# A change to a kernel

A Trainium2 kernel in raw Bass. Each change is traced through the code before it is run; then its result is given, and at the end why.

## The inputs

From the reference program:

~~~python
kernel_name = 'mk_gnn_preln_d1_gnn_r8_cac31f'
_drawn_inputs = setup_inputs
def setup_inputs(seed: int=0):
    np.random.seed(seed)
    _w = jnp.asarray
    def _rec_inputs():
        import jax
        import jax.numpy as jnp
        _gk = jax.random.key(seed)
        x = -0.0003713 + 1 * jax.random.normal(jax.random.fold_in(_gk, 1), (6250, 128), jnp.float32)
        _s = jax.random.randint(jax.random.fold_in(_gk, 2), (50000,), 0, 6250, jnp.int32)
        _d = jax.random.randint(jax.random.fold_in(_gk, 3), (50000,), 0, 6250, jnp.int32)
        _loop = jnp.arange(6250, dtype=jnp.int32)
        src = jnp.concatenate([_s, _d, _loop])
        dst = jnp.concatenate([_d, _s, _loop])
        _o = jnp.argsort(dst, stable=True)
        src = src[_o]
        dst = dst[_o]
        edge_type_8 = jax.random.randint(jax.random.fold_in(_gk, 12), (106250,), 0, 8, jnp.int32)
        return (x, src, dst, edge_type_8)
    x, src, dst, edge_type_8 = _rec_inputs()
    def _L0_gnn_setup():
        import jax, jax.numpy as jnp
        import numpy as np
        N_NODES = 12500
        N_EDGES = 75000
        DIM = 128
        NUM_RELS = 8
        key = jax.random.key(seed)
        k_x, k_ei, k_et, k_w, k_root = jax.random.split(key, 5)
        x = jax.random.normal(k_x, (N_NODES, DIM), dtype=jnp.float32)
        edge_index = jax.random.randint(k_ei, (2, N_EDGES), 0, N_NODES, dtype=jnp.int64)
        edge_type = jax.random.randint(k_et, (N_EDGES,), 0, NUM_RELS, dtype=jnp.int64)
        W = jax.random.normal(k_w, (NUM_RELS, DIM, DIM), dtype=jnp.float32) * 0.05
        W_root = jax.random.normal(k_root, (DIM, DIM), dtype=jnp.float32) * 0.05
        bias = jnp.zeros((DIM,), dtype=jnp.float32)
        return {'x': x, 'W': W, 'W_root': W_root, 'bias': bias, 'edge_index': edge_index, 'edge_type': edge_type}
    _L0_gnn_all = _L0_gnn_setup()
    _L0_gnn_in = {k: v for k, v in _L0_gnn_all.items() if k in ('W', 'W_root', 'bias')}
    del _L0_gnn_all
    return {'x': x, 'src': src, 'dst': dst, 'edge_type_8': edge_type_8, 'L0_gnn_W': _L0_gnn_in['W'], 'L0_gnn_W_root': _L0_gnn_in['W_root'], 'L0_gnn_bias': _L0_gnn_in['bias']}
def setup_inputs(seed=0):
    import zlib
    import numpy as np
    out = dict(_drawn_inputs(seed))
    spreads = {'L0_gnn_bias': (0.0, 0.1)}
    factors = {}
    for name, (base, spread) in spreads.items():
        noise = np.random.default_rng([zlib.crc32(name.encode()), seed]).standard_normal(out[name].shape)
        drawn = base * np.exp(spread * noise) if base else spread * noise
        out[name] = jnp.asarray(drawn.astype(out[name].dtype))
    for name, factor in factors.items():
        out[name] = (out[name] * factor).astype(out[name].dtype)
    return out
~~~

## The kernel

This version passes the check below. Parts that the changes do not touch are left out, as marked.

~~~python
from contextlib import ExitStack
from math import ceil, floor, sqrt
import numpy as np
import concourse.bass as bass
from concourse import mybir
P = 128
F = 128
R = 8
N = 6250
E = 106250
WHOLE = 48
SPARE = 5
RAW = P + SPARE
TILES = WHOLE + ceil((E - WHOLE * P) / RAW)
GT = 3
GROUPS = 5
IT = GT * GROUPS
BLK = 116
ITERS = ceil(TILES / IT)
BLOCKS = ceil(N / BLK)
LAG = 2
GALL = ceil(TILES / GT)
ENDG = (ITERS - 1) * GROUPS
LASTB = range(BLOCKS - LAG - 1, BLOCKS)
ENDB = LASTB[0] - 1
ENDI = ITERS - 2
EARLY = ENDI * GROUPS
LASTN = N - (BLOCKS - 1) * BLK
LC = N // P
REST = N - P * LC
REST_CUTS = (0, REST // 16 * 16, REST)
NORM_CUTS = [0, 4] + list(range(10, 47, 6)) + [LC + 1]
NORM_STEPS = len(NORM_CUTS) - 1
LOADS = 6
CH = BLOCKS // LOADS
BLK_CUTS = (0, BLK // 16 * 16, BLK)
# ... lines 37 to 39 left out
RC = 126
RG = RC // GT
CHUNKS = ceil(TILES / RC)
ROWS_L = TILES - (CHUNKS - 1) * RC
PAD_DST = N
PAD_TYPE = 31
# ... lines 46 to 51 stand in the diff
    a, b = j * NODES_PER_TILE, (j + 1) * NODES_PER_TILE
# ... lines 53 to 66 stand in the diff
STATICS = LAG + 5
ZERO_CUTS = [0, 3200, 4800, 6400, 8000, 2 * R * (SPAN + WINN)]
ZERO_STEPS = len(ZERO_CUTS) - 1
H_STORES = 16 * (NORM_STEPS + len(REST_CUTS) - 1)
NODE_BITS = 13
NOWHERE = 1023
HOLE = float(NOWHERE << NODE_BITS)
LOOPS = 16
SLOTS = 32
ABOVE = 4096.0
LOOP_FLAG = 1024.0
PARTS = ((0, 1), (1, 2), (3, 2), (5, 2))
# ... lines 79 to 83 left out
def rgcn(nc, x, src, dst, etype, w, w_root, bias, out):
    f32, bf16, i32 = mybir.dt.float32, mybir.dt.bfloat16, mybir.dt.int32
    ALU, ACT, AX = mybir.AluOpType, mybir.ActivationFunctionType, mybir.AxisListType
    table = nc.dram_tensor("h_table", [N, F], f32, kind="Internal").ap()
    sums = nc.dram_tensor("segment_sums", [TRASH + P, VW], f32, kind="Internal").ap()
    with ExitStack() as ctx:
        def sb(name, shape, dt=f32):
            return ctx.enter_context(nc.sbuf_tensor(name, shape, dt))
        def pb(name, shape, dt=f32):
            return ctx.enter_context(nc.psum_tensor(name, shape, dt))
        def sem(name):
            return ctx.enter_context(nc.semaphore(name))
        x_all = sb("x_all", [P, BLOCKS, F])
# ... lines 97 to 109 left out
        e_rows_i = sb("e_rows_i", [RC, 3, CHUNKS, RAW + 1], i32)
# ... lines 111 to 127 left out
        top = sb("top", [RC, CHUNKS, SLOTS])
        words_i = sb("words_i", [P, 2 * RC], i32)
        key_i = sb("key_i", [P, 2 * RC], i32)
        src_i = sb("src_i", [P, CHUNKS * RC], i32)
        key_f = sb("key_f", [P, CHUNKS * RC])
        loop_key = sb("loop_key", [GT * SLOTS, CHUNKS * RG])
# ... lines 134 to 143 stand in the diff
        own_part = sb("own_part", [P, R, BLK])
        cnt_row = sb("cnt_row", [1, R, BLK])
# ... lines 146 to 155 stand in the diff
        ident = sb("ident", [P, P])
        ones = sb("ones", [P, P])
        ones_bf = sb("ones_bf", [P, P], bf16)
        flags_bf = sb("flags_bf", [GT * SLOTS, P], bf16)
        iota = sb("iota", [P, WIN])
# ... lines 161 to 183 left out
        g_x = sb("g_x", [P, F])
        g_out = sb("g_out", [P, F])
# ... lines 186 to 188 left out
        g_eq = sb("g_eq", [P, P])
        g_low = sb("g_low", [P, P])
        g_before = sb("g_before", [P, P])
        g_col = sb("g_col", [P, 3])
        g_row = sb("g_row", [P, 1])
# ... lines 194 to 201 stand in the diff
        edges_in = [sem("src_in"), sem("dst_in"), sem("type_in")]
        x_in = [sem(f"x_in{c}") for c in range(NORM_STEPS)]
        pads, ident_made, iota_made, laps_made, low_made, rows_made = (
            sem("pads"), sem("ident_made"), sem("iota_made"), sem("laps_made"), sem("low_made"), sem("rows_made"))
        eps_made, ones_made, zeros_made, ring_cleared, top_made = (
            sem("eps_made"), sem("ones_made"), sem("zeros_made"), sem("ring_cleared"), sem("top_made"))
        table_loaded = sem("table_loaded")
        stats_done, aggr_done, std_ready, rstd_done, norm_ready = (
            sem("stats_done"), sem("aggr_done"), sem("std_ready"), sem("rstd_done"), sem("norm_ready"))
        h_ready, h_stored = sem("h_ready"), sem("h_stored")
        t_stats_done, t_aggr_done, t_std_ready, t_rstd_done, t_norm_ready, t_h_ready = (
            sem("t_stats_done"), sem("t_aggr_done"), sem("t_std_ready"), sem("t_rstd_done"), sem("t_norm_ready"), sem("t_h_ready"))
        h_blocks_in, x_blocks_in = sem("h_blocks_in"), sem("x_blocks_in")
        src0_f, dst_conv, type_conv, src_conv = sem("src0_f"), sem("dst_conv"), sem("type_conv"), sem("src_conv")
        src0_T, heads_ready, base_T, laps_T = sem("src0_T"), sem("heads_ready"), sem("base_T"), sem("laps_T")
        src0_i, base_ready, minus_base_ready = sem("src0_i"), sem("base_ready"), sem("minus_base_ready")
        laps_ready, at_ready, near_step = sem("laps_ready"), sem("at_ready"), sem("near_step")
        off_step, prep_step = sem("off_step"), sem("prep_step")
        word_low = sem("word_low")
        words_full, words_T, words_sb, key_i_ready, src_ready, key_ready = (
            sem("words_full"), sem("words_T"), sem("words_sb"), sem("key_i_ready"), sem("src_ready"), sem("key_ready"))
        top_full, loops_T, loop_key_ready = sem("top_full"), sem("loops_T"), sem("loop_key_ready")
        idx_ready, onehot_ready, loophot_ready = sem("idx_ready"), sem("onehot_ready"), sem("loophot_ready")
        gathered = [sem(f"gathered{j}") for j in range(2 * IT)]
        group_summed, group_added = sem("group_summed"), sem("group_added")
        passed = sem("passed")
        fold_done, summed, cnt_taken, slot_clear = sem("fold_done"), sem("summed"), sem("cnt_taken"), sem("slot_clear")
        own_h, own_T, own_sb, own_part_made, blk_made = (
# ... lines 230 to 236 stand in the diff
        g_idx_ready, g_gathered, g_keys, g_spread = sem("g_idx_ready"), sem("g_gathered"), sem("g_keys"), sem("g_spread")
        g_eq_ready, g_summed, g_put_ready, g_put_written = (
            sem("g_eq_ready"), sem("g_summed"), sem("g_put_ready"), sem("g_put_written"))
        g_in, g_sums_in, g_means, g_T = sem("g_in"), sem("g_sums_in"), sem("g_means"), sem("g_T")
        g_own, g_own_T, g_own_sb, g_means_sb, g_z, g_y, g_stored = (
            sem("g_own"), sem("g_own_T"), sem("g_own_sb"), sem("g_means_sb"), sem("g_z"), sem("g_y"), sem("g_stored"))
        block = ctx.enter_context(nc.Block())
        def static(i, value=0):
            return isinstance(i, int) and i == value
        def tiles_in(i, q):
            return GT if not isinstance(i, int) else max(0, min(GT, TILES - i * IT - q * GT))
        def block_of(i, lag):
            return i - lag if not isinstance(i, int) or 0 <= i - lag < BLOCKS else None
        def slot_at(i):
            return IT if isinstance(i, int) and i in (1, 3) else 0
        def uses_of(i):
            return (i // 2 + 1) if isinstance(i, int) and i < AHEAD - 1 else i - 1
        def from_x(i, q):
            return isinstance(i, int) and i * GROUPS + q < XG
        def part_at(i, q, step_i, step_q):
# ... lines 257 to 264 stand in the diff
            for i in range(0, STATICS):
                iteration(i)
            before_loop()
            with eng.Fori(STATICS, ENDI) as i:
                iteration(i)
            end()
# ... lines 271 to 278 stand in the diff
        badT = acc_flat[0:1, 1024:1025]
        heads_of = ident[0:RC, 0:RC].rearrange("p (g j) -> p g j", j=GT)
        @block.sync
        def _(sp):
            def rows_of(v, t, rows, chunks, w, step=RAW):
                ap = [[step, rows], [1, w]] if chunks is None else [[step, rows], [RC * step, chunks], [1, w]]
                return bass.AP(v.tensor, start_of(t), ap)
            def chunks(a, v):
                w, done = RAW + (a == 1), edges_in[a]
                sp.dma_start(e_rows_i[0:WHOLE, a, 0, 0:w], rows_of(v, 0, WHOLE, None, w, P)).then_inc(done, 16)
                sp.dma_start(e_rows_i[WHOLE:RC, a, 0, 0:w], rows_of(v, WHOLE, RC - WHOLE, None, w)).then_inc(done, 16)
                sp.dma_start(e_rows_i[:, a, 1:CHUNKS - 1, 0:w], rows_of(v, RC, RC, CHUNKS - 2, w)).then_inc(done, 16)
                sp.dma_start(e_rows_i[0:ROWS_L - 1, a, CHUNKS - 1, 0:w],
                             rows_of(v, RC * (CHUNKS - 1), ROWS_L - 1, None, w)).then_inc(done, 16)
                sp.dma_start(e_rows_i[ROWS_L - 1:ROWS_L, a, CHUNKS - 1, 0:EDGES_L],
                             rows_of(v, TILES - 1, 1, None, EDGES_L)).then_inc(done, 16)
            x_rows = x[0:P * LC, :].rearrange("(p c) f -> p c f", c=LC)
            table_rows = table[0:P * LC, :].rearrange("(p c) f -> p c f", c=LC)
            def load_x(k):
                at = slice(NORM_CUTS[k], min(NORM_CUTS[k + 1], LC))
                sp.dma_start(x_all[:, at, :], x_rows[:, at, :]).then_inc(x_in[k], 16)
                if k == NORM_STEPS - 1:
                    for a, e in zip(REST_CUTS[:-1], REST_CUTS[1:]):
                        sp.dma_start(x_all[a:e, LC, :], x[P * LC + a:P * LC + e, :]).then_inc(x_in[k], 16)
# ... lines 303 to 313 left out
            for k in range(NORM_STEPS):
                at = slice(NORM_CUTS[k], min(NORM_CUTS[k + 1], LC))
                sp.wait_ge(h_ready, NORM_CUTS[k + 1])
                sp.dma_start(table_rows[:, at, :], h_all[:, at, :]).then_inc(h_stored, 16)
# ... lines 318 to 371 left out
        def _(pool):
# ... lines 373 to 393 left out
            def first_gathers(i):
                for j in range(IT):
# ... lines 396 to 403 left out
                    slot, t = slot_at(i) + j, i * IT + j
# ... lines 405 to 444 left out
        def _(act):
# ... lines 446 to 448 left out
            def deviations(k):
                at = slice(NORM_CUTS[k], NORM_CUTS[k + 1])
                act.wait_ge(aggr_done, k + 1)
                nc.scalar.activation(std[:, at], mv[:, at, 1], ACT.Sqrt, bias=eps[:, :]).then_inc(std_ready, 1)
            def tile_deviations(q):
                at = slice(q * GT, (q + 1) * GT)
# ... lines 455 to 460 left out
            for k in range(NORM_STEPS):
# ... lines 462 to 477 left out
                for c in range(NORM_CUTS[k], NORM_CUTS[k + 1]):
                    nc.scalar.activation(h_all[:, c, :], x_all[:, c, :], ACT.Relu, bias=nmr[:, c:c + 1],
                                         scale=rstd[:, c:c + 1]).then_inc(h_ready, 1)
# ... lines 481 to 494 left out
            def tile_h(q):
                act.wait_ge(t_norm_ready, q + 1)
                for t in range(q * GT, (q + 1) * GT):
                    nc.scalar.activation(hg[:, t, :], hg[:, t, :], ACT.Relu, bias=t_nmr[:, t:t + 1],
                                         scale=t_rstd[:, t:t + 1]).then_inc(t_h_ready, 1)
# ... lines 500 to 544 left out
            def iteration(i):
                b = block_of(i, LAG)
                slot = slot_of(b) if b is not None else None
# ... lines 548 to 577 left out
            def end():
                b1, b2, b3 = LASTB
# ... lines 580 to 596 left out
            with act.If(general):
                def block_h(b, n):
# ... lines 599 to 607 left out
                    for r in range(R):
                        at = (r % (R // 2)) * BLK
# ... lines 610 to 615 left out
        def _(dve):
# ... lines 617 to 627 left out
            def moments(k):
                dve.wait_ge(x_in[k], 16 * (len(REST_CUTS) if k == NORM_STEPS - 1 else 1))
                for c in range(NORM_CUTS[k], NORM_CUTS[k + 1]):
                    last = nc.vector.bn_stats(stats[:, c, :], x_all[:, c, :])
# ... lines 632 to 635 left out
                for c in range(NORM_CUTS[k], NORM_CUTS[k + 1]):
                    last = nc.vector.bn_aggr(mv[:, c, :], stats[:, c, :])
                last.then_inc(aggr_done, 1)
            def scales(k):
                at = slice(NORM_CUTS[k], NORM_CUTS[k + 1])
# ... lines 641 to 645 left out
            def tile_moments(q):
                for t in range(q * GT, (q + 1) * GT):
                    dve.wait_ge(gathered[t], 16)
                    last = nc.vector.bn_stats(t_stats[:, t, :], hg[:, t, :])
                last.then_inc(t_stats_done, 1)
                dve.wait_ge(t_stats_done, q + 1)
                for t in range(q * GT, (q + 1) * GT):
                    last = nc.vector.bn_aggr(t_mv[:, t, :], t_stats[:, t, :])
                last.then_inc(t_aggr_done, 1)
            def tile_scales(q):
                at = slice(q * GT, (q + 1) * GT)
# ... lines 657 to 684 left out
            steps = [0]
# ... lines 686 to 717 left out
            def spare_into_hole(part, k):
# ... lines 719 to 723 left out
                last = nc.vector.tensor_tensor(words[:, 0:n, 0:P], words[:, 0:n, 0:P], fill[:, k % 2, 0:n, :], ALU.add)
# ... lines 725 to 729 left out
            def loop_tops(part):
# ... lines 731 to 738 left out
                for k in range(n):
                    last = nc.vector.max(out=top[:, c0 + k, 8:LOOPS], in_=loop_rest[:, k, :])
                last.then_inc(top_full, 1)
# ... lines 742 to 755 left out
            def loop_keys(part):
                c0, n = PARTS[part]
                dve.wait_ge(loops_T, part + 1)
                nc.vector.tensor_scalar(loop_key[:, c0 * RG:(c0 + n) * RG], loopsT[:, 0:n * RG],
                                        -1.0, ABOVE, ALU.mult, ALU.add).then_inc(loop_key_ready, 1)
# ... lines 761 to 766 left out
            def loops_differ(part):
                c0, n = PARTS[part]
                checked(nc.vector.scalar_tensor_tensor(out=unequal[:, 0:n, :], in0=e_rows[:, 0, c0:c0 + n, 0:RAW], scalar=HOLE,
                                                       in1=dst_of[:, c0:c0 + n, 0:RAW], op0=ALU.add, op1=ALU.subtract))
                checks_done()
                checked(nc.vector.tensor_tensor(unequal[:, 0:n, :], unequal[:, 0:n, :], ends[:, 0:n, :], ALU.mult))
                checks_done()
            def extremes(part):
                c0, n = PARTS[part]
# ... lines 776 to 781 stand in the diff
                    clear_ring(k)
                if k == 5:
                    group_heads()
                if k == 7:
                    group_bases()
# ... lines 787 to 805 left out
            def windows_in_ring():
                dve.wait_ge(low_made, 1)
                dve.wait_ge(base_ready, 1)
                nc.vector.tensor_tensor(dev[:, :], base[:, 0:GALL], low[:, 0:GALL], ALU.subtract).then_inc(near_step, 1)
                dve.wait_ge(near_step, 1)
                nc.vector.tensor_scalar(near[:, :], dev[:, :], 0.0, float(LIVE * BLK - WINN), ALU.max,
                                        ALU.min).then_inc(near_step, 1)
                dve.wait_ge(near_step, 2)
                nc.vector.tensor_scalar(near[:, EARLY:], near[:, EARLY:], float(BLK), None, ALU.max).then_inc(near_step, 1)
                dve.wait_ge(near_step, 3)
                nc.vector.tensor_tensor(near[:, :], near[:, :], low[:, 0:GALL], ALU.add).then_inc(near_step, 1)
                dve.wait_ge(laps_made, 1)
                dve.wait_ge(near_step, 4)
# ... lines 819 to 846 stand in the diff
                    dve.wait_ge(group_added, g)
                dve.wait_ge(group_summed, g + 1)
                nc.vector.tensor_tensor(ring[:, :, :, at], ring[:, :, :, at],
                                        acc[:, q, :, :].rearrange("p a (r n) -> p a r n", r=R),
                                        ALU.add).then_inc(group_added, 1)
            def finish_sums(b, groups):
                dve.wait_ge(group_added, groups)
                def fold():
                    k = b // RING
                    nc.vector.tensor_tensor(ring[:, :, :, 0:WINN], ring[:, :, :, 0:WINN], ring[:, :, :, SPAN:],
                                            ALU.add).then_inc(fold_done, 1)
                    dve.wait_ge(fold_done, 2 * k + 1)
                    if isinstance(b, int) and b + RING >= BLOCKS:
                        return
                    nc.vector.memset(ring[:, :, :, SPAN:], 0.0).then_inc(fold_done, 1)
                    dve.wait_ge(fold_done, 2 * k + 2)
                    settled(dve)
                if not isinstance(b, int):
                    with dve.If((b % RING) == 0):
                        fold()
                elif b % RING == 0:
                    fold()
                dve.sem_inc(summed, 1)
# ... lines 870 to 939 stand in the diff
                        tile_scales(g + 1)
                    if static(i):
                        if q == 0:
# ... lines 943 to 953 stand in the diff
                        run_ends(part_at(i, q, 0, 0))
                    if part_at(i, q, 0, 1) is not None:
                        ranks_and_words(part_at(i, q, 0, 1))
                    if part_at(i, q, 0, 2) is not None:
                        loops_differ(part_at(i, q, 0, 2))
                    if part_at(i, q, 0, 3) is not None:
                        spare_into_hole(part_at(i, q, 0, 3), 0)
                        spare_into_hole(part_at(i, q, 0, 3), 1)
                    if part_at(i, q, 0, 4) is not None:
# ... lines 963 to 978 left out
            def check_order():
                cols, c1 = [], 4 * len(PARTS)
# ... lines 981 to 1008 left out
                for values, op, limit in ((dev[:, :], ALU.max, LIVE * BLK - WINN + 0.5), (dev[:, :], ALU.min, -0.5),
                                          (dev[:, EARLY:], ALU.min, BLK - 0.5), (base[:, 0:1], ALU.max, 0.5)):
                    c = len(cols)
                    checked(nc.vector.tensor_reduce(ext[:, c:c + 1], values, AX.X, op))
                    cols.append((limit, ALU.is_gt if op == ALU.max else ALU.is_lt))
                assert len(cols) == CHECKS
                checks_done()
                for c, (limit, cmp) in enumerate(cols):
                    last = nc.vector.tensor_scalar(bad[:, c:c + 1], ext[:, c:c + 1], limit, None, cmp)
                checked(last)
                checks_done()
# ... lines 1020 to 1084 stand in the diff
            with dve.If(general):
                def chained(ins, k):
                    ins.then_inc(g_step, 1)
                    dve.wait_ge(g_step, k)
                    settled(dve)
                chained(nc.vector.memset(g_h[:, F:VW], 0.0), 1)
                chained(nc.vector.memset(g_h[:, F:F + 1], 1.0), 2)
                dve.wait_ge(g_const, 3)
                TILE_STEPS = 6
                def edge_tile(t):
# ... lines 1095 to 1108 left out
                    nc.vector.tensor_scalar(g_key[:, :], ones[:, :], key, None, ALU.mult).then_inc(g_keys, 1)
                    dve.wait_ge(g_spread, t + 1)
                    nc.vector.tensor_scalar(g_eq[:, :], fin[:, 0, 0:P], key, None, ALU.is_equal).then_inc(g_eq_ready, 1)
# ... lines 1112 to 1118 left out
                    nc.vector.scalar_tensor_tensor(out=g_put[:, :], in0=g_col[:, 1:2], scalar=g_col[:, 2:3],
                                                   in1=g_row[:, :], op0=ALU.mult, op1=ALU.add).then_inc(g_put_written, 1)
# ... lines 1121 to 1123 left out
                    nc.vector.tensor_copy(g_v[:, :], fin[:, 1, 0:VW]).then_inc(g_put_ready, 1)
# ... lines 1125 to 1128 left out
                def block_means(b, n, first_step):
# ... lines 1130 to 1134 left out
                    for r in range(R):
                        last = nc.vector.tensor_scalar(g_s[0:n, r, 0:F], g_s[0:n, r, 0:F], g_c[0:n, r:r + 1], None, ALU.mult)
# ... lines 1137 to 1139 left out
                    nc.vector.tensor_tensor(g_out[0:n, :], zp[0:n, 0:F], g_x[0:n, :], ALU.add).then_inc(g_y, 1)
# ... lines 1141 to 1145 left out
        def _(pe):
# ... lines 1147 to 1155 left out
            def word_transposes(part):
                c0, n = PARTS[part]
                pe.wait_ge(words_full, part + 1)
                for k in range(n):
                    last = nc.tensor.transpose(wordsT[:, k * RC:(k + 1) * RC], words[:, k, 0:P], ident[0:RC, 0:RC])
                last.then_inc(words_T, 1)
            def loop_transposes(part):
# ... lines 1163 to 1165 left out
                for k in range(n):
                    for j in range(GT):
                        last = nc.tensor.matmul(loopsT[j * SLOTS:(j + 1) * SLOTS, k * RG:(k + 1) * RG],
                                                top[:, c0 + k, :], heads_of[:, :, j], start=True, stop=True,
                                                tile_position=(0, j * SLOTS))
                last.then_inc(loops_T, 1)
# ... lines 1172 to 1177 left out
            def count_laps():
                pe.wait_ge(laps_ready, 1)
                nc.tensor.matmul(lapsT, ones[:, 0:1], laps[:, :], start=True, stop=True).then_inc(laps_T, 1)
            def sums_of(i, q, n):
                g = i * GROUPS + q
# ... lines 1183 to 1201 stand in the diff
                nc.tensor.matmul(acc[:, q, 1, :], flags_bf[:, :], loophot[:, q, :],
                                 start=False, stop=True, skip_group_check=True).then_inc(group_summed, 1)
# ... lines 1204 to 1210 stand in the diff
                pe.wait_ge(own_sb, b + 1)
                settled(pe)
                for r in range(R):
                    last = nc.tensor.transpose(cntT[:, r:r + 1], cnt_row[:, r, :], ident[0:1, 0:1])
                last.then_inc(cnt_T, 1)
# ... lines 1216 to 1226 stand in the diff
                                            start=True, stop=True)
                if done is not None:
                    last.then_inc(done, 1)
            def root(n, first_one):
                nc.tensor.matmul(zp[0:n, 0:F], hT[:, 0:n], wr_sb[:, :], start=first_one, stop=False)
                return nc.tensor.matmul(zp[0:n, 0:F], ones[0:1, 0:n], bias_sb[:, :], start=False, stop=True)
            def root_of(b):
                pe.wait_ge(cnt_sb, b + 1)
                root(BLK, True).then_inc(z_root, 1)
            def iteration(i):
                b, done = block_of(i, LAG), block_of(i, LAG + 1)
                for q in range(GROUPS):
# ... lines 1239 to 1247 left out
                    if static(i, 2) and q == 0:
                        pe.wait_ge(at_ready, 1)
# ... lines 1250 to 1262 left out
                    if part_at(i, q, 1, 1) is not None:
                        pe.wait_ge(group_added, i * GROUPS + q - 2)
                        word_transposes(part_at(i, q, 1, 1))
                    if part_at(i, q, 1, 3) is not None:
                        pe.wait_ge(group_added, i * GROUPS + q - 2)
# ... lines 1268 to 1270 left out
            def end():
                b1, b2, b3 = LASTB
# ... lines 1273 to 1308 left out
            with pe.If(general):
# ... lines 1310 to 1315 left out
                def block_out(b, n):
# ... lines 1317 to 1319 left out
                    for r in range(R):
                        at = (r % (R // 2)) * BLK
                        last = nc.tensor.transpose(fin[:, r // (R // 2), at:at + n], g_s[0:n, r, 0:F], ident[0:n, 0:n])
# ... lines 1323 to 1345 left out
~~~

## The check

Each version is built for the chip and then run in the instruction-level simulator with its race detector on. The run must end, and the outputs must be finite and agree with the reference within bounds. A version can fail by a data race, a semaphore race, a deadlock, NaN or inf, wrong values, a read of memory that it has not written, or a refusal by the build. The simulator fills memory that was never written with NaN and refuses most reads of bytes that still belong to an earlier tile. The race detector takes semaphore waits and drains, with what follows from them, as order. Queue order serves between TensorE's matmuls and transposes, except in the row-tile case below; on another engine it does not order a compute instruction's write after an earlier compute instruction's read, whatever the distance. It also counts as data races, when nothing orders them, two engines on one PSUM bank and 32-partition quadrant, reads included; two matmuls from different row tiles of one tiling mode into one bank and quadrant; and two Pool instructions in which different Q7 cores both read or both write the same 16 partitions, the cores being counted from each operand's start partition. A wait on an engine's compute instruction covers its earlier compute instructions. Most reads of SBUF or PSUM bytes last written under another tensor's name are refused, padding included.

## Change 1, to the kernel above

~~~diff
--- before.py
+++ after.py
@@ -46,6 +46,9 @@
 EPS = 1e-5
 NODES_PER_TILE = N * RAW / E
 FLAT = 6.0
+HOT = 24
+HOT_STEP = 4
+PLACES = 8
 def start_of(t):
     return t * P if t <= WHOLE else WHOLE * P + (t - WHOLE) * RAW
 def window(j):
@@ -53,14 +56,12 @@
     spread = lambda nodes: FLAT * sqrt(nodes * N / E)
     return max(0, floor(a - spread(a))), ceil(b + 1 + spread(b))
 EDGES_L = E - start_of(TILES - 1)
-WINDOWS = [window(j) for j in range(GT)]
-WINN = WINDOWS[-1][1]
+WINDOWS = [(max(a, j * HOT_STEP), min(b, j * HOT_STEP + HOT)) for j, (a, b) in enumerate(map(window, range(GT)))]
+WINN = (GT - 1) * HOT_STEP + HOT
 WIN = WINN * R
-OHW = max(b - a for a, b in WINDOWS) * R
 SPAN = RING * BLK
 TRASH = ceil(BLOCKS * SEG / P) * P
 INV_STEPS = 3
-ADDS = R + 1
 VW = F + 4
 XG = 8
 AHEAD = LAG + 3
@@ -134,10 +135,10 @@
         base = sb("base", [P, CHUNKS * RG])
         near = sb("near", [P, GALL])
         laps = sb("laps", [P, GALL])
-        at_i = sb("at_i", [1, GALL], i32)
+        at_i = sb("at_i", [1, ITERS, PLACES], i32)
         idx = sb("idx", [P, IT], i32)
         hg = sb("hg", [P, 2 * IT, F])
-        onehot = sb("onehot", [P, IT, OHW])
+        onehot = sb("onehot", [P, IT, R, HOT])
         loophot = sb("loophot", [GT * SLOTS, GROUPS, WIN], bf16)
         ring = sb("ring", [P, 2, R, SPAN + WINN])
         blk = sb("blk", [P, R, BLK])
@@ -146,10 +147,10 @@
         cnt = sb("cnt", [BLK, R])
         unflag = sb("unflag", [BLK, R])
         cnt1 = sb("cnt1", [BLK, R])
-        inv = sb("inv", [BLK, R])
+        inv = sb("inv", [BLK, R + 1])
         h_own = sb("h_own", [P, F])
         hT = sb("hT", [P, BLK])
-        even = sb("even", [BLK, F])
+        y_sum = sb("y_sum", [BLK, F])
         w_sb = sb("w_sb", [P, R, F])
         wr_sb = sb("wr_sb", [P, F])
         bias_sb = sb("bias_sb", [1, F])
@@ -194,8 +195,9 @@
         g_s = hg[:, :, :].rearrange("p s f -> p (s f)")[:, 0:R * VW].rearrange("p (r v) -> p r v", r=R)
         g_c = sb("g_c", [P, R])
         acc = pb("acc", [P, GROUPS, 2, 256])
-        fin = pb("fin", [P, 2, 512])
-        zp = pb("zp", [P, 512])
+        z = pb("z", [P, 3, 512])
+        fin = z[:, 0:2, :]
+        zp = z[:, 2, :]
         cntT = zp[0:BLK, P:P + R]
         ownT = zp[:, 256:256 + BLK]
         src0_in, consts_in = sem("src0_in"), sem("consts_in")
@@ -230,7 +232,7 @@
             sem("own_h"), sem("own_T"), sem("own_sb"), sem("own_part_made"), sem("blk_made"))
         cnt_T, cnt_sb, inv_step = sem("cnt_T"), sem("cnt_sb"), sem("inv_step")
         z_low, z_root, z_high = sem("z_low"), sem("z_root"), sem("z_high")
-        term_added, y_ready, stored = sem("term_added"), sem("y_ready"), sem("stored")
+        scaled, y_summed, y_ready, stored = sem("scaled"), sem("y_summed"), sem("y_ready"), sem("stored")
         check_step, bad_ready, bad_sum, flag_ready = sem("check_step"), sem("bad_ready"), sem("bad_sum"), sem("flag_ready")
         g_zeroed, g_added, g_step, g_const = sem("g_zeroed"), sem("g_added"), sem("g_step"), sem("g_const")
         g_edges, g_padded = sem("g_edges"), sem("g_padded")
@@ -257,8 +259,6 @@
             if not isinstance(i, int) or q != step_q or not (i - step_i) % 2 or not 1 <= i - step_i <= 2 * len(PARTS) - 3:
                 return None
             return (i - step_i + 1) // 2
-        def terms_before(b):
-            return (ADDS - 1) * b + (max(0, b - ENDB) if isinstance(b, int) else 0)
         def settled(eng):
             eng.sem_inc(passed, 1)
         def run_iterations(eng, iteration, end, before_loop=lambda: None):
@@ -271,8 +271,10 @@
         acc_flat = acc[:, :, :, :].rearrange("p q a w -> p (q a w)")
         leadT = acc_flat[0:RC, 1024:1024 + CHUNKS]
         baseT = acc_flat[:, 2048:2048 + CHUNKS * RG]
-        fin_flat = fin[:, :, :].rearrange("p a w -> p (a w)")
-        lapsT = fin_flat[0:1, 0:GALL]
+        z_flat = z[:, :, :].rearrange("p a w -> p (a w)")
+        lapsT = z_flat[0:1, 0:GALL]
+        products = e_rows_i[:, :, :, :].rearrange("p a c e -> p (a c e)")[0:BLK, 0:(R + 1) * F].bitcast(f32)
+        products = products.rearrange("p (r f) -> p r f", f=F)
         src0T = zp[:, 0:WHOLE]
         wordsT = acc_flat[:, 1536:1536 + 2 * RC]
         loopsT = acc_flat[0:GT * SLOTS, 0:2 * RG]
@@ -776,6 +778,7 @@
                 for k, (v, op) in enumerate(((ends, ALU.max), (ends, ALU.min), (unequal, ALU.max), (unequal, ALU.min))):
                     checked(nc.vector.tensor_reduce(ext[0:RC, 4 * part + k:4 * part + k + 1], v[:, 0:n, :], AX.XY, op))
             nc.vector.memset(top[:, :, :], 0.0).then_inc(top_made, 1)
+            nc.vector.memset(inv[:, R:R + 1], 1.0).then_inc(eps_made, 1)
             for k in range(NORM_STEPS):
                 moments(k)
                 if 1 <= k < ZERO_STEPS:
@@ -819,28 +822,29 @@
                 nc.vector.tensor_scalar(laps[:, :], near[:, :], laps_at[:, 0:1], None, ALU.is_ge).then_inc(laps_ready, 1)
             def places():
                 dve.wait_ge(laps_T, 1)
-                nc.vector.scalar_tensor_tensor(out=at_i[:, :], in0=lapsT, scalar=-float(SPAN), in1=near[0:1, :],
-                                               op0=ALU.mult, op1=ALU.add).then_inc(at_ready, 1)
+                for p0, p1 in ((2, GROUPS), (GROUPS, (ITERS - 1) * GROUPS), ((ITERS - 1) * GROUPS, GALL + 2)):
+                    rows, cols = slice(p0 // GROUPS, (p1 - 1) // GROUPS + 1), slice(p0 % GROUPS, (p1 - 1) % GROUPS + 1)
+                    span = lambda v: v.rearrange("p (i q) -> p i q", q=cols.stop - cols.start)
+                    last = nc.vector.scalar_tensor_tensor(out=at_i[:, rows, cols], in0=span(lapsT[:, p0 - 2:p1 - 2]),
+                                                          scalar=-float(SPAN), in1=span(near[0:1, p0 - 2:p1 - 2]),
+                                                          op0=ALU.mult, op1=ALU.add)
+                last.then_inc(at_ready, 1)
                 dve.wait_ge(at_ready, 1)
                 dve.wait_ge(ring_cleared, ZERO_STEPS)
-            by_node = iota[:, :].rearrange("p (r n) -> p r n", r=R)
-            def onehots(i, q, n, between):
+            nodes_by_tile = bass.AP(iota[:, :].tensor, 0, [[WIN, P], [HOT_STEP, GT], [WINN, R], [1, HOT]])
+            def places_of(i, q0=0, q1=GROUPS):
+                at = [dve.alloc_register(f"at{i if isinstance(i, int) else 'loop'}_{q}") for q in range(q0, q1)]
+                dve.load(at, at_i[0:1, bass.ds(i, 1), q0:q1].rearrange("p a q -> p (a q)"))
+                return q0 * [None] + [dve.snap(reg, donate=True, min_val=0, max_val=SPAN - 1) for reg in at]
+            def onehots(i, q):
                 g = i * GROUPS + q
-                if not static(i):
-                    dve.wait_ge(group_summed, g - GROUPS + 1)
-                for j in range(n):
-                    t = q * GT + j
-                    a, e = WINDOWS[j]
-                    nc.vector.tensor_scalar(onehot[:, t, 0:(e - a) * R].rearrange("p (r n) -> p r n", r=R), by_node[:, :, a:e],
-                                            key_f[:, bass.ds(i * IT + t, 1)], None,
-                                            ALU.is_equal).then_inc(onehot_ready, 1)
-                    if between:
-                        between.pop(0)()
+                nc.vector.tensor_tensor(onehot[:, q * GT:(q + 1) * GT, :, :], nodes_by_tile,
+                                        key_f[:, bass.ds(g * GT, GT)].unsqueeze(2).unsqueeze(3)
+                                        .to_broadcast([P, GT, R, HOT]), ALU.is_equal).then_inc(onehot_ready, 1)
                 nc.vector.tensor_scalar(loophot[:, q, :], iota[0:GT * SLOTS, :], loop_key[:, bass.ds(g, 1)], None,
                                         ALU.is_equal).then_inc(loophot_ready, 1)
-            def add_group(g, q, n, cleared_slots):
-                start = dve.value_load(at_i[0:1, bass.ds(g, 1)], min_val=0, max_val=SPAN - 1)
-                at = bass.ds(start, WINN)
+            def add_group(g, q, place, cleared_slots=None):
+                at = bass.ds(place, WINN)
                 if cleared_slots is not None:
                     dve.wait_ge(slot_clear, cleared_slots)
                 if not static(g):
@@ -870,70 +874,58 @@
             def make_block(b):
                 slot = bass.ds((b % RING) * BLK, BLK)
                 dve.wait_ge(own_sb, b + 1)
-                settled(dve)
                 nc.vector.scalar_tensor_tensor(out=own_part[:, :, :], in0=ring[:, 1, :, slot], scalar=LOOP_FLAG / 2,
                                                in1=hT[:, :].unsqueeze(1).to_broadcast([P, R, BLK]),
                                                op0=ALU.is_ge, op1=ALU.mult).then_inc(own_part_made, 1)
                 if not static(b):
                     dve.wait_ge(z_high, b)
-                    settled(dve)
                 dve.wait_ge(own_part_made, b + 1)
-                settled(dve)
                 nc.vector.tensor_tensor(blk[:, :, :], ring[:, 0, :, slot], own_part[:, :, :], ALU.add).then_inc(blk_made, 1)
-            def inverse_counts(b):
-                def without_flag():
-                    dve.wait_ge(cnt_sb, b + 1)
-                    nc.vector.tensor_scalar(unflag[:, :], cnt[:, :], LOOP_FLAG / 2, 1.0 - LOOP_FLAG, ALU.is_ge,
-                                            ALU.mult).then_inc(inv_step, 1)
-                def at_least_one():
-                    dve.wait_ge(inv_step, INV_STEPS * b + 1)
-                    nc.vector.scalar_tensor_tensor(out=cnt1[:, :], in0=cnt[:, :], scalar=1.0, in1=unflag[:, :],
-                                                   op0=ALU.max, op1=ALU.add).then_inc(inv_step, 1)
-                def inverse():
-                    if not static(b):
-                        dve.wait_ge(y_ready, b)
-                    dve.wait_ge(inv_step, INV_STEPS * b + 2)
-                    settled(dve)
-                    nc.vector.reciprocal(inv[:, :], cnt1[:, :]).then_inc(inv_step, 1)
-                return [without_flag, at_least_one, inverse]
-            def add_terms(b, terms):
+            def without_flag(b):
+                dve.wait_ge(cnt_sb, b + 1)
+                nc.vector.tensor_scalar(unflag[:, :], cnt[:, :], LOOP_FLAG / 2, 1.0 - LOOP_FLAG, ALU.is_ge,
+                                        ALU.mult).then_inc(inv_step, 1)
+            def at_least_one(b):
+                dve.wait_ge(inv_step, INV_STEPS * b + 1)
+                nc.vector.scalar_tensor_tensor(out=cnt1[:, :], in0=cnt[:, :], scalar=1.0, in1=unflag[:, :],
+                                               op0=ALU.max, op1=ALU.add).then_inc(inv_step, 1)
+            def inverse(b):
+                dve.wait_ge(inv_step, INV_STEPS * b + 2)
+                nc.vector.reciprocal(inv[:, 0:R], cnt1[:, :]).then_inc(inv_step, 1)
+            def scale(b, r0, r1, done):
+                zs = z_flat[0:BLK, 0:(R + 1) * F].rearrange("p (r f) -> p r f", f=F)
+                if r0 == 0:
+                    dve.wait_ge(inv_step, INV_STEPS * (b + 1))
+                if static(b) and r0 == 0:
+                    dve.wait_ge(type_conv, CHUNKS)
+                    dve.wait_ge(eps_made, 4)
+                dve.wait_ge(z_high if r1 > R else z_low, b + 1)
+                last = nc.vector.tensor_tensor(products[:, r0:r1, :], zs[:, r0:r1, :],
+                                               inv[:, r0:r1].unsqueeze(2).to_broadcast([BLK, r1 - r0, F]), ALU.mult)
+                if done is not None:
+                    last.then_inc(done, 1)
+            def sum_terms(b):
+                dve.wait_ge(scaled, b + 1)
+                nc.vector.tensor_reduce(y_sum[:, :], products.rearrange("p r f -> p f r"), AX.X, ALU.add).then_inc(y_summed, 1)
+            def add_x(b):
                 x_b = x_all[0:BLK, bass.ds(b, 1), :].rearrange("p a f -> p (a f)")
-                def term(k):
-                    def step():
-                        done = y_ready if k == ADDS - 1 else term_added
-                        if k == 0:
-                            if static(b):
-                                dve.wait_ge(x_blocks_in, 16 * (LOADS * (len(BLK_CUTS) - 1) + 1))
-                            dve.wait_ge(z_root, b + 1)
-                            nc.vector.tensor_tensor(x_b, zp[0:BLK, 0:F], x_b, ALU.add).then_inc(done, 1)
-                            return
-                        r = k - 1
-                        if r == 0:
-                            dve.wait_ge(z_low, b + 1)
-                            dve.wait_ge(inv_step, INV_STEPS * (b + 1))
-                        if r == R // 2:
-                            dve.wait_ge(z_high, b + 1)
-                        dve.wait_ge(term_added, terms_before(b) + k)
-                        at = (r % (R // 2)) * F
-                        nc.vector.scalar_tensor_tensor(out=x_b, in0=fin[0:BLK, r // (R // 2), at:at + F],
-                                                       scalar=inv[:, r:r + 1], in1=x_b,
-                                                       op0=ALU.mult, op1=ALU.add).then_inc(done, 1)
-                    return step
-                return [term(k) for k in terms]
+                if static(b):
+                    dve.wait_ge(x_blocks_in, 16 * (LOADS * (len(BLK_CUTS) - 1) + 1))
+                dve.wait_ge(y_summed, b + 1)
+                nc.vector.tensor_tensor(x_b, y_sum[:, :], x_b, ALU.add).then_inc(y_ready, 1)
             def iteration(i):
                 b, done = block_of(i, LAG), block_of(i, LAG + 1)
+                at = None if static(i) else places_of(i)
                 for q in range(GROUPS):
                     g = i * GROUPS + q
-                    between = []
+                    onehots(i, q)
                     if done is not None:
                         if q == 1:
-                            between = inverse_counts(done)
-                        if q >= 2:
-                            between = add_terms(done, range((q - 2) * 3, (q - 1) * 3))
-                    if tiles_in(i, q):
-                        onehots(i, q, tiles_in(i, q), between)
-                    for step in between:
-                        step()
+                            without_flag(done)
+                        if q == 2:
+                            scale(done, 0, R + 1, scaled)
+                        if q == 3:
+                            sum_terms(done)
                     if isinstance(g, int) and g + 2 < XG:
                         tile_moments(g + 2)
                     if isinstance(g, int) and g + 1 < XG:
@@ -943,11 +935,19 @@
                             windows_in_ring()
                         if q == 1:
                             places()
-                    if not (isinstance(g, int) and (g < 2 or g - 2 >= GALL)):
-                        at = (i - 1, q + 3) if q < 2 else (i, q - 2)
-                        add_group(g - 2, at[1], tiles_in(*at), 2 * (done + 1) if q == 2 and done is not None else None)
+                            at = places_of(i, 2)
+                    if not isinstance(g, int) or g >= 2:
+                        add_group(g - 2, (q - 2) % GROUPS, at[q],
+                                  2 * (done + 1) if q == 2 and done is not None else None)
+                    if done is not None:
+                        if q == 1:
+                            at_least_one(done)
+                        if q == 4:
+                            add_x(done)
                     if q == 1 and b is not None:
-                        finish_sums(b, min(i * GROUPS, GALL) if isinstance(i, int) else i * GROUPS)
+                        finish_sums(b, i * GROUPS)
+                    if q == 1 and done is not None:
+                        inverse(done)
                     if q == 3 and b is not None:
                         make_block(b)
                     if part_at(i, q, 0, 0) is not None:
@@ -1020,65 +1020,58 @@
                 nc.vector.tensor_reduce(bad1[:, :], bad[:, :], AX.X, ALU.max).then_inc(bad_ready, 1)
                 dve.wait_ge(key_ready, len(PARTS))
                 dve.wait_ge(loop_key_ready, len(PARTS))
-            def in_turn(steps):
-                for step in steps:
-                    step()
-            def add_last_terms(b):
-                x_b = x_all[0:BLK, b, :]
-                dve.wait_ge(z_root, b + 1)
-                nc.vector.tensor_tensor(x_b, zp[0:BLK, 0:F], x_b, ALU.add).then_inc(term_added, 1)
-                dve.wait_ge(z_low, b + 1)
-                dve.wait_ge(inv_step, INV_STEPS * (b + 1))
-                for r in range(R):
-                    z = fin[0:BLK, r // (R // 2), (r % (R // 2)) * F:(r % (R // 2) + 1) * F]
-                    if r == R // 2:
-                        dve.wait_ge(z_high, b + 1)
-                    if r == 0:
-                        dve.wait_ge(y_ready, b)
-                        nc.vector.tensor_scalar(even[:, :], z, inv[:, r:r + 1], None, ALU.mult).then_inc(term_added, 1)
-                    else:
-                        to = x_b if r % 2 else even[:, :]
-                        dve.wait_ge(term_added, terms_before(b) + r)
-                        nc.vector.scalar_tensor_tensor(out=to, in0=z, scalar=inv[:, r:r + 1], in1=to,
-                                                       op0=ALU.mult, op1=ALU.add).then_inc(term_added, 1)
-                dve.wait_ge(term_added, terms_before(b + 1))
-                nc.vector.tensor_tensor(x_b, even[:, :], x_b, ALU.add).then_inc(y_ready, 1)
+            def inverse_counts(b):
+                without_flag(b)
+                at_least_one(b)
+                inverse(b)
+            def terms(b):
+                scale(b, 0, R + 1, scaled)
+                sum_terms(b)
+                add_x(b)
             def end():
                 b1, b2, b3 = LASTB
-                onehots(ENDI, 0, GT, [])
-                add_group(EARLY - 2, 3, GT, None)
-                onehots(ENDI, 1, GT, inverse_counts(ENDB - 1))
-                add_group(EARLY - 1, 4, GT, None)
+                at, at_last = places_of(ENDI), places_of(ITERS - 1, 0, GALL + 2 - (ITERS - 1) * GROUPS)
+                onehots(ENDI, 0)
+                add_group(EARLY - 2, 3, at[0])
+                onehots(ENDI, 1)
+                inverse_counts(ENDB - 1)
+                add_group(EARLY - 1, 4, at[1])
                 finish_sums(ENDB, EARLY)
                 finish_sums(b1, EARLY)
-                onehots(ENDI, 2, GT, add_terms(ENDB - 1, range(0, 3)))
-                add_group(EARLY, 0, GT, 2 * ENDB)
+                onehots(ENDI, 2)
+                scale(ENDB - 1, 0, R + 1, scaled)
+                add_group(EARLY, 0, at[2], 2 * ENDB)
                 make_block(ENDB)
-                onehots(ENDI, 3, GT, add_terms(ENDB - 1, range(3, 6)))
-                add_group(EARLY + 1, 1, GT, None)
-                in_turn(add_terms(ENDB - 1, range(6, ADDS)))
-                onehots(ENDI, 4, GT, inverse_counts(ENDB))
+                onehots(ENDI, 3)
+                sum_terms(ENDB - 1)
+                add_group(EARLY + 1, 1, at[3])
+                add_x(ENDB - 1)
+                onehots(ENDI, 4)
+                inverse_counts(ENDB)
+                add_group(EARLY + 2, 2, at[4])
                 for q in range(2):
-                    onehots(ITERS - 1, q, GT, [])
-                add_last_terms(ENDB)
-                add_group(EARLY + 2, 2, GT, None)
+                    onehots(ITERS - 1, q)
+                terms(ENDB)
                 make_block(b1)
-                add_group(EARLY + 3, 3, GT, None)
-                in_turn(inverse_counts(b1))
+                add_group(EARLY + 3, 3, at_last[0])
+                inverse_counts(b1)
                 dve.wait_ge(bad_sum, 1)
                 nc.vector.tensor_scalar(flag[:, :], badT, 1.0, None, ALU.min).then_inc(flag_ready, 1)
-                add_last_terms(b1)
-                add_group(EARLY + 4, 4, GT, None)
+                add_group(EARLY + 4, 4, at_last[1])
+                terms(b1)
                 finish_sums(b2, ENDG)
                 make_block(b2)
-                in_turn(inverse_counts(b2))
-                add_group(ENDG, 0, GT, None)
-                add_last_terms(b2)
-                add_group(ENDG + 1, 1, GT, None)
+                inverse_counts(b2)
+                add_group(ENDG, 0, at_last[2])
+                terms(b2)
+                add_group(ENDG + 1, 1, at_last[3])
                 finish_sums(b3, GALL)
                 make_block(b3)
-                in_turn(inverse_counts(b3))
-                add_last_terms(b3)
+                inverse_counts(b3)
+                scale(b3, 0, R // 2, None)
+                scale(b3, R // 2, R + 1, scaled)
+                sum_terms(b3)
+                add_x(b3)
             run_iterations(dve, iteration, end, check_order)
             dve.wait_ge(flag_ready, 1)
             general = dve.value_load(flag[0:1, 0:1], min_val=0, max_val=1)
@@ -1183,19 +1176,20 @@
                 if not static(i):
                     pe.wait_ge(group_added, g - GROUPS + 1)
                 both = acc[:, q, :, :].rearrange("p a (r n) -> p a r n", r=R)
+                pe.wait_ge(onehot_ready, g + 1)
                 for j in range(n):
                     t = q * GT + j
                     a, e = WINDOWS[j]
-                    hot = onehot[:, t, 0:(e - a) * R]
-                    pe.wait_ge(onehot_ready, i * IT + t + 1)
+                    hot = slice(a - j * HOT_STEP, e - j * HOT_STEP)
                     slot = slot_at(i) + t
                     if from_x(i, q):
                         pe.wait_ge(t_h_ready, i * IT + t + 1)
                     else:
                         pe.wait_ge(gathered[slot], 16 * uses_of(i))
-                    nc.tensor.matmul(both[:, 0, :, a:e], hg[:, slot, :], hot.rearrange("p (r n) -> p r n", r=R),
+                    nc.tensor.matmul(both[:, 0, :, a:e], hg[:, slot, :], onehot[:, t, :, hot],
                                      start=(j == 0), stop=(j == n - 1), skip_group_check=True)
-                    halves = hot.bitcast(bf16).rearrange("p (r n h) -> p r n h", r=R, h=2)[:, :, :, 1]
+                    halves = onehot[:, t, :, :].rearrange("p r n -> p (r n)").bitcast(bf16)
+                    halves = halves.rearrange("p (r n h) -> p r n h", r=R, h=2)[:, :, hot, 1]
                     nc.tensor.matmul(both[:, 1, :, a:e], ones_bf[:, :], halves,
                                      start=False, stop=False, skip_group_check=True)
                 pe.wait_ge(loophot_ready, g + 1)
@@ -1204,7 +1198,7 @@
             def own_transpose(b):
                 pe.wait_ge(own_h, b + 1)
                 if not static(b):
-                    pe.wait_ge(term_added, terms_before(b - 1) + 1)
+                    pe.wait_ge(scaled, b)
                 nc.tensor.transpose(ownT, h_own[0:BLK, :], ident[0:BLK, 0:BLK]).then_inc(own_T, 1)
             def count_transposes(b):
                 pe.wait_ge(cnt_taken, b + 1)
@@ -1216,11 +1210,8 @@
             def relations(b, r0, r1, done):
                 if r0 == 0:
                     pe.wait_ge(blk_made, b + 1)
-                if not static(b) and r0 % (R // 2) == 0:
-                    if r0 == 0:
-                        pe.wait_ge(term_added, terms_before(b - 1) + R // 2 + 1)
-                    else:
-                        pe.wait_ge(y_ready, b)
+                if not static(b) and r0 == 0:
+                    pe.wait_ge(scaled, b)
                 for r in range(r0, r1):
                     at = (r % (R // 2)) * F
                     last = nc.tensor.matmul(fin[0:BLK, r // (R // 2), at:at + F], blk[:, r, :], w_sb[:, r, :],
~~~

### Trace

1. Hunks in order.
 - Constants: HOT=24, HOT_STEP=4 and PLACES=8 added; `WINDOWS` clipped, OHW and ADDS dropped.
 - Buffers: `at_i` [1, ITERS, 8], `onehot` [P, IT, R, 24], `inv` one column wider, `even` becomes `y_sum`.
 - PSUM: `fin` and `zp` become views of `z` [P,3,512].
 - Semaphores: `term_added` replaced by `scaled` and `y_summed`. `products` aliases `e_rows_i`.
 - DVE: memset of `inv[:, R]`, three-piece `places`, `places_of`, one `tensor_tensor` per group in `onehots`, `scale`/`sum_terms`/`add_x`, and a reordered iteration and end.
 - PE: one `onehot_ready` wait per group, new slices, waits on `scaled`.

2. Constants. TILES=801, ITERS=54, BLOCKS=54, GALL=267, ENDI=52, EARLY=260, ENDG=265, LASTB=51..53, ENDB=50. Nodes per tile are 7.82. The old windows are (0,13), (3,23), (9,32); the new ones are (0,13), (4,23), (9,32). WINN = 8+24 = 32, as before, so the key layout r*32+n holds. Could a key at node 3 in tile 1 be lost? Tile 1 starts after 133 edges of its group, and nodes 0 to 3 would need more than 133 edges against a mean near 68 and a deviation near 8. The drawn data will not do that.

3. The one-hot operand. `nodes_by_tile` has offsets 4j+32r+n, at most 8+224+23 = 255, inside the 256-wide row; the partition step is WIN, one row of `iota`. There are three free dims, as in the existing ring add. PE slices are j=0: 0..13, j=1: 0..19, j=2: 1..24, equal in width to the `both` columns. `halves` views 384 bf16 as 8x24x2 and takes the upper half. Columns 0..31 are all covered.

4. Removed wait `dve.wait_ge(group_summed, g - GROUPS + 1)`. Does anything order rewriting `onehot` slot q after the PE read of group g-5? Before `onehots` for g, DVE ran `add_group(g-3)`, which waited `group_summed` >= g-2, above the needed g-4. At g=5 the count waited is 3 against 1; for g=260 it is 258 against 256; for g=265, after group 262, it is 263 against 261; for g=266, 263 against 262. `loophot` is covered by the same waits.

5. `onehot_ready` now rises once per group, and PE waits for g+1. The order of calls is 0 to 266, the last two from `range(2)`. This count agrees.

6. `places`. Pieces (2,5), (5,265), (265,269): rows 0, 1..52, 53; columns 2:5, 0:5, 0:4; source lengths 3, 260, 4, total 267. Row i column q holds group 5i+q-2. Row 0 is read from column 2, after `at_ready`. Row 53 is read with q1 = 269-265 = 4, so the unwritten padding is never loaded. In the end part `at[0..4]` are groups 258..262 and `at_last[0..3]` are 263..266, matching the calls. The DVE wait on the last piece covers the two before it. Register names are distinct per iteration, and the number of loads replaced equals the number of registers taken; more are live at once (nine in the end). The Trainium skill does not say how many there are.

7. PSUM views. `z` is three banks beside the five of `acc`: eight, as before. `z_flat` r*128 gives relations 0-3 in bank 0, 4-7 in bank 1, and index 8 at 1024, which is `zp[:, 0:F]`. `scale` has one PSUM input of 9x128 over three banks and one SBUF input, which the Trainium skill's PSUM page allows (at most one tensor input from PSUM per VectorE instruction).

8. Data hazards among the new DVE steps.
 - `scale(b)` overwrites `products` after `sum_terms(b-1)` read it: `add_x(b-1)` waited `y_summed` >= b. Ordered.
 - `inverse(b)` lost its `y_ready` wait. The reader of `inv` is now `scale(b-1)`, and `sum_terms(b-1)` waited `scaled` >= b.
 - `sum_terms(b)` overwrites `y_sum`, read by `add_x(b-1)`. Its wait `scaled` >= b+1 is on a later DVE instruction than that read, so it covers it.
 - `cnt1`: `scale(b-1)` waited `inv_step` >= 3b. `unflag`: `inverse(b-1)` waited 3(b-1)+2.
 - For b3 the first half raises nothing, but the second raises `scaled` and covers it.

9. PE against DVE on the z banks. `own_transpose(b)` and `relations(b, 0, ..)` wait `scaled` >= b, so no z bank is written while block b-1 is being read. `count_transposes(b)` waits `own_sb` >= b+1, which lies after that transpose. ACT's reading of `cntT` precedes `cnt_sb`, on which `without_flag` waits, so ACT and DVE do not meet on the `zp` bank there.

10. Does `scale` see the root? It waits `z_high`, not `z_root`. This is covered if PE issues `root_of(b)` before the last relation. The PE iteration lines are left out; the names are declared low, root, high, and no printed line contradicts that order.

11. Can the earlier `z_high` wait deadlock? `scale(done)` sits at q=2, while formerly the first `z_high` wait came after the q=3 one-hots. PE must issue the last relation of block done before needing `onehots(i, 3)`, and before `own_transpose(b)`, which waits `scaled`. The passing `end` had `make_block(ENDB)` waiting `z_high` >= 50 before `onehots(ENDI, 3)`, which supports the first condition there. The iteration's PE lines are left out, so this remains open. `sums_of(i, 2)` needs `group_added` >= 5i-2, and 5i are added by then, so that part does not block.

12. `products` over `e_rows_i`: 1152 of 2814 elements, on partitions 0..115, same tensor name. It covers all src chunks and the first dst chunks. First write is at i=3, q=2, with `dve.wait_ge(type_conv, CHUNKS)`. Whether that covers the src conversion depends on left-out lines; the printed later parts read `e_rows`, a different name from `e_rows_i`. `eps_made` >= 4 counts the new memset, with the other three increments in left-out lines.

13. SBUF growth: 480 B for `onehot`, 660 B for `at_i`, 4 B for `inv`. `y_sum` equals `even`. Small. The reduce over a strided view of `products` gives 116x128 in fp32, and the new sum order is well inside rounding.

14. Weighing: no printed line fails. The riskiest access is the write of `products` over `e_rows_i`, guarded by the `type_conv` wait; next is the `z_high` wait at q=2, which would be a deadlock if PE issued late. The reuse hazards from removed waits close on `add_group`, `sum_terms` and `add_x`. The forecast is a pass, with a deadlock or a data race as the remaining possibilities.

Verdict before the run: it passes the check (chance of passing: 66 in 100).

### Result

The version passed the check. It also gave the right result on a Trainium2 chip.

## Why change 1 passed

A near version read memory that it had not written, or went out of bounds:

~~~text
RuntimeError: Attempt to read data for sbuf tensor at_i (id: 47) accessed memory that's partially uninitialized
~~~

From that version to this one:

~~~diff
--- before.py
+++ after.py
@@ -833,10 +833,8 @@
                 dve.wait_ge(ring_cleared, ZERO_STEPS)
             nodes_by_tile = bass.AP(iota[:, :].tensor, 0, [[WIN, P], [HOT_STEP, GT], [WINN, R], [1, HOT]])
-            def places_of(i):
-                at = [dve.alloc_register(f"at{i if isinstance(i, int) else 'loop'}_{q}") for q in range(GROUPS)]
-                row = at_i[0:1, i, 0:GROUPS] if isinstance(i, int) else \
-                    at_i[0:1, bass.ds(i, 1), 0:GROUPS].rearrange("p a q -> p (a q)")
-                dve.load(at, row)
-                return [dve.snap(reg, donate=True, min_val=0, max_val=SPAN - 1) for reg in at]
+            def places_of(i, q0=0, q1=GROUPS):
+                at = [dve.alloc_register(f"at{i if isinstance(i, int) else 'loop'}_{q}") for q in range(q0, q1)]
+                dve.load(at, at_i[0:1, bass.ds(i, 1), q0:q1].rearrange("p a q -> p (a q)"))
+                return q0 * [None] + [dve.snap(reg, donate=True, min_val=0, max_val=SPAN - 1) for reg in at]
             def onehots(i, q):
                 g = i * GROUPS + q
@@ -938,5 +936,5 @@
                         if q == 1:
                             places()
-                            at = places_of(i)
+                            at = places_of(i, 2)
                     if not isinstance(g, int) or g >= 2:
                         add_group(g - 2, (q - 2) % GROUPS, at[q],
@@ -1033,5 +1031,5 @@
             def end():
                 b1, b2, b3 = LASTB
-                at, at_last = places_of(ENDI), places_of(ITERS - 1)
+                at, at_last = places_of(ENDI), places_of(ITERS - 1, 0, GALL + 2 - (ITERS - 1) * GROUPS)
                 onehots(ENDI, 0)
                 add_group(EARLY - 2, 3, at[0])
~~~

`at_i` became [1, ITERS, PLACES], 54 rows of 8, and `places` writes only 267 of those 432 entries: columns 2 to 4 of row 0, columns 0 to 4 of rows 1 to 52, and columns 0 to 3 of row 53. Row `i`, column `q` holds the place of group 5i+q-2, so the first two entries of row 0 and the fifth of row 53 belong to no group and stay unwritten.

The change is right because each load asks only for written columns: `at = places_of(i, 2)` for row 0 and `places_of(ITERS - 1, 0, GALL + 2 - (ITERS - 1) * GROUPS)`, which stops at 4, for row 53. `q0 * [None]` keeps the index equal to `q`.

The near version loaded `0:GROUPS` everywhere. Its message names `at_i` and partially uninitialized memory, which fits a five-wide load of row 0 or row 53. Row 0 comes first in the program and is the likely one; the message does not name the row. The rule is the stated check: a load like this one, of bytes never written, is refused.

The one-hot slots also keep their order without the removed wait: before `onehots` for group g, `add_group(g-3)` has waited `group_summed` to g-2, past the g-4 needed; for the last group, 266, only `add_group(262)` has run, and its 263 is still past the 262 needed.

The trace in hindsight. The forecast was right. Step 6 decided it: its pieces, lengths 3, 260 and 4, and both cut loads recount, and it names the padding that the near version read. Step 2 has one false number: "Tile 1 starts after 133 edges of its group". `start_of` steps by P up to tile 48, so in the first 16 groups it is 128; 128 against a mean of 68 leaves the conclusion standing. Steps 10, 11 and 12 rested on left-out lines: where PE issues the root, whether the `z_high` wait at q=2 can block, and whether `type_conv` covers the last use of `e_rows_i`. The pass settles these three for the checked run, and the chip gave the right result too. The removed `settled` calls were not examined.

To carry over. When per-item loads are replaced by one load of a padded row, list which entries of the first and last rows are written and check that the load's bounds stop there.
